# A change to a kernel

A Trainium2 kernel in raw Bass. Each change is traced through the code before it is run; then its result is given, and at the end why.

## The inputs

From the reference program:

~~~python
kernel_name = 'mk_hybrid_d1_jaxref_r8_71bbf6'
~~~

The reference program's inputs, by name, type and shape:

~~~text
L0_attn_a_in_features: float32 [8, 512, 128]
L0_attn_a_w_q: float32 [1024, 128]
L0_attn_a_w_k: float32 [1024, 128]
L0_attn_a_w_v: float32 [1024, 128]
L0_attn_a_w_o: float32 [128, 1024]
L0_attn_b_Wq: float32 [16, 128, 64]
L0_attn_b_Wk: float32 [16, 128, 64]
L0_attn_b_Wv: float32 [16, 128, 64]
L0_attn_b_Wo: float32 [1024, 128]
L0_attn_b_gamma: float32 [128]
L0_attn_b_beta: float32 [128]
L0_ffn_Win: float32 [128, 64]
L0_ffn_bin_: float32 [64]
L0_ffn_W1: float32 [64, 16]
L0_ffn_b1: float32 [64, 16]
L0_ffn_W2: float32 [64, 16]
L0_ffn_b2: float32 [64]
L0_ffn_Wout: float32 [64, 128]
L0_ffn_bout: float32 [128]
~~~

## The kernel

This version passes the check below. Parts that the changes do not touch are left out, as marked.

~~~python
from contextlib import ExitStack
import concourse.bass as bass
from concourse import mybir
F32 = mybir.dt.float32
F32R = mybir.dt.float32r
F16 = mybir.dt.float16
BF16 = mybir.dt.bfloat16
ALU = mybir.AluOpType
ACT = mybir.ActivationFunctionType
AX = mybir.AxisListType
P = 128
MASKED = -3.0e38
LN_EPS = 1e-5
LN_B_EPS = 1e-3
TINY = 1e-30
UNIT_ROWS = [(0, 1), (2,), (3,)]
NU = len(UNIT_ROWS)
SCORE_AT = {0: 0, 1: 256, 2: 0, 3: 0}
SCORE_N = {0: 256, 1: 256, 2: 384, 3: 512}
def unit_blocks(u):
    return [(i, j) for i in UNIT_ROWS[u] for j in range(i + 1)]
def hybrid_kernel(nc, x_in, a_wq, a_wk, a_wv, a_wo, b_wq, b_wk, b_wv, b_wo, gamma, beta,
                  f_win, f_bin, f_w1, f_b1, f_w2, f_b2, f_wout, f_bout, out):
    B, S, D = x_in.shape
    H, _, E = b_wq.shape
    O = a_wq.shape[0]
    M, INNER = f_w1.shape
    QB = S // P
    NT = B * QB
    OC = O // P
    HP = H // 2
    PAIRS = B * HP
    J = INNER // 2
    SLOTS = 2 * HP
    assert D == P and S == 4 * P and 2 * E == P and 2 * M == P and H * E == O
    with ExitStack() as ctx:
        def sb(name, shape, dt=F32):
            return ctx.enter_context(nc.sbuf_tensor(name, shape, dt))
        sems = {}
        def sem(name):
            if name not in sems:
                sems[name] = ctx.enter_context(nc.semaphore(name))
            return sems[name]
        def wait(eng, name, count):
            if isinstance(count, int) and count <= 0:
                return
            eng.wait_ge(sem(name), count)
        bank = [ctx.enter_context(nc.psum_tensor(f"bank{i}", [P, 512], F32)) for i in range(8)]
# ... lines 49 to 57 left out
        bout_sb = sb("bout_sb", [P, P])
# ... lines 59 to 68 left out
        vo_a = sb("vo_a", [P, P])
# ... lines 70 to 79 left out
        x_sb = sb("x_sb", [P, NT, P])
        yt = sb("yt", [P, B * S])
        xt_hi = sb("xt_hi", [P, B * S], F32R)
        xt_lo = sb("xt_lo", [P, B * S], F32R)
        prob = [sb(f"prob{u}", [P, 512]) for u in range(NU)]
        prob_t_hi = [sb(f"prob_t_hi{u}", [P, 512], F16) for u in range(NU)]
        prob_t_lo = [sb(f"prob_t_lo{u}", [P, 512], F16) for u in range(NU)]
        def split_product(pe, dst, lhs_hi, lhs_lo, rhs_hi, rhs_lo, start=True, stop=True):
            pe.matmul(dst, lhs_hi, rhs_hi, start=start, stop=False)
            pe.matmul(dst, lhs_hi, rhs_lo, start=False, stop=False)
            return pe.matmul(dst, lhs_lo, rhs_hi, start=False, stop=stop)
        def scores(pe, dst, u, g_hi, g_lo, x_hi, x_lo, at):
            for i in UNIT_ROWS[u]:
                c, n = SCORE_AT[i], SCORE_N[i]
                split_product(pe, dst[:, c:c + n], g_hi[:, i * P:(i + 1) * P], g_lo[:, i * P:(i + 1) * P],
                              x_hi[:, bass.ds(at, n)], x_lo[:, bass.ds(at, n)], stop=False)
                last = pe.matmul(dst[:, c + i * P:c + (i + 1) * P], ident_bf[:, :], mask_bf[:, :],
                                 start=False, stop=True)
            return last
        def row_maxima(dve, src, u, neg_max):
            for i in UNIT_ROWS[u]:
                c = SCORE_AT[i]
                last = dve.tensor_reduce(neg_max[:, i:i + 1], src[:, c:c + (i + 1) * P], AX.X, ALU.max,
                                         negate=True)
            return last
        def exponentials(act, src, u, neg_max, sums):
            at = 0
            for i in UNIT_ROWS[u]:
                c, n = SCORE_AT[i], (i + 1) * P
                last = act.activation(prob[u][:, at:at + n], src[:, c:c + n], ACT.Exp,
                                      bias=neg_max[:, i:i + 1], accum_out=sums[:, i:i + 1])
                at += n
            return last
        def transposes(pe, dst, src, n):
            for k in range(n):
                last = pe.transpose(dst[:, k * P:(k + 1) * P], src[:, k * P:(k + 1) * P], ident[:, :])
            return last
        def weighted_values(pe, dst, u, v_hi, v_lo):
            k = 0
            for i, j in unit_blocks(u):
                blk = slice(k * P, (k + 1) * P)
                pe.matmul(dst(i), prob_t_hi[u][:, blk], v_hi(j), start=(j == 0), stop=False)
                pe.matmul(dst(i), prob_t_hi[u][:, blk], v_lo(j), start=False, stop=False)
                last = pe.matmul(dst(i), prob_t_lo[u][:, blk], v_hi(j), start=False, stop=(j == i))
                k += 1
            return last
        def prepare_loads_scalar(act):
            for dst, src in a_loads:
                act.dma_start(dst, src).then_inc(sem(LOADED_A), 16)
        def prepare_loads_sync(sp):
            for dst, src in b_loads:
                sp.dma_start(dst, src).then_inc(sem(LOADED_B), 16)
            sp.wait_ge(sem("b2_zeroed"), 1)
            for dst, src in f_loads:
                sp.dma_start(dst, src).then_inc(sem(LOADED_F), 16)
# ... lines 135 to 201 left out
        def prepare_vector(dve):
# ... lines 203 to 225 left out
                .then_inc(sem("vo_a"), 1)
# ... lines 227 to 236 left out
            dve.tensor_tensor(wv_b_lo[:, :], wv_b[:, :, :].rearrange("p h e -> p (h e)"), wv_b_hi[:, :].bitcast(F32),
                              ALU.subtract).then_inc(sem("wv_b_lo"), 1)
            dve.wait_ge(sem("wo_b_hi"), 1)
            dve.tensor_tensor(wo_b_parts[:, :, 1, :], wo_b[:, :, :], wo_b_parts[:, :, 0, :].bitcast(F32),
                              ALU.subtract).then_inc(sem("wo_b_lo"), 1)
        class Norm:
            def __init__(self, name, eps):
                self.name, self.eps = name, eps
                self.stats = sb(f"{name}_stats", [P, QB, 6])
                self.mean_var = sb(f"{name}_mean_var", [P, QB, 2])
                self.neg_mean = sb(f"{name}_neg_mean", [P, QB])
                self.var_eps = sb(f"{name}_var_eps", [P, QB])
                self.rstd = sb(f"{name}_rstd", [P, QB])
                self.y = sb(f"{name}_y", [P, QB, P])
                self.settle = sb(f"{name}_settle", [P, 2])
            def tokens(self):
                return self.y[:, :, :].rearrange("p a d -> p (a d)")
        def norm_statistics(dve, norm, src, n):
            for i in range(QB):
                last = dve.bn_stats(norm.stats[:, i, :], src(i))
            last.then_inc(sem(f"{norm.name}_st"), 1)
            wait(dve, f"{norm.name}_y", n)
            wait(dve, f"{norm.name}_st", n + 1)
            dve.memset(norm.settle[:, 0:1], 0.0)
            for i in range(QB):
                last = dve.bn_aggr(norm.mean_var[:, i, :], norm.stats[:, i, :])
            last.then_inc(sem(f"{norm.name}_mv"), 1)
        def norm_apply(pool, norm, src, n, free=()):
            name = norm.name
            wait(pool, f"{name}_mv", n + 1)
            pool.tensor_tensor(norm.neg_mean[:, :], norm.mean_var[:, :, 0], minus_one[:, :], ALU.mult)\
                .then_inc(sem(f"{name}_small"), 1)
            pool.tensor_tensor(norm.var_eps[:, :], norm.mean_var[:, :, 1], norm.eps[:, :], ALU.add)\
                .then_inc(sem(f"{name}_small"), 1)
            wait(pool, f"{name}_small", 3 * n + 2)
            pool.tensor_tensor(norm.rstd[:, :], norm.var_eps[:, :], rs_power[:, :], ALU.pow)\
                .then_inc(sem(f"{name}_small"), 1)
            for s, c in free:
                wait(pool, s, c)
            wait(pool, f"{name}_small", 3 * n + 3)
            pool.tensor_tensor(norm.settle[:, 1:2], minus_one[:, 0:1], minus_one[:, 0:1], ALU.mult)
            for i in range(QB):
                last = pool.tensor_scalar(norm.y[:, i, :], src(i), norm.neg_mean[:, i:i + 1], norm.rstd[:, i:i + 1],
                                          ALU.add, ALU.mult)
            last.then_inc(sem(f"{name}_y"), 1)
        ffn_norm = Norm("fn", ln_eps)
        ffn_x_hi = sb("ffn_x_hi", [P, S], F32R)
        ffn_x_lo = sb("ffn_x_lo", [P, S], F32R)
        ffn_s = sb("ffn_s", [P, S])
        ffn_g = sb("ffn_g", [P, S])
        ffn_xb = sb("ffn_xb", [P, QB, P])
        x_next = sb("x_next", [P, QB, P])
        x_attn = sb("x_attn", [P, QB, P])
        x_ffn = sb("x_ffn", [P, QB, P])
        x_done = sb("x_done", [P, QB, P])
        def seq(b):
            return bass.ds(b * QB, QB)
        def ffn_project_pe(pe, bk, n, before=()):
            wait(pe, f"fn_y", n + 1)
            for s, c in before:
                wait(pe, s, c)
            transposes(pe, bk, ffn_norm.tokens(), QB)\
                .then_inc(sem("f_xt_ps"), 1)
        def ffn_s_pe(pe, bk, n):
            wait(pe, "f_xt_lo", n + 1)
            split_product(pe, bk[:, :], win_hi[:, :], win_lo[:, :], ffn_x_hi[:, :], ffn_x_lo[:, :])\
                .then_inc(sem("f_s_ps"), 1)
        def ffn_out_pe(pe, bk, n):
            wait(pe, "f_add", J * n + J)
            for i in range(QB):
                last = pe.matmul(bk[:, i * P:(i + 1) * P], ffn_g[:, i * P:(i + 1) * P], wout2[:, :],
                                 start=True, stop=True)
            last.then_inc(sem("f_o_ps"), 1)
        def ffn_xhi_act(act, bk, n):
            wait(act, "f_xt_ps", n + 1)
            wait(act, "f_s_ps", n)
            act.copy(ffn_x_hi[:, :], bk[:, :]).then_inc(sem("f_xt_hi"), 1)
        def ffn_xlo_dve(dve, bk, n):
            wait(dve, "f_xt_hi", n + 1)
            dve.tensor_tensor(ffn_x_lo[:, :], bk[:, :], ffn_x_hi[:, :].bitcast(F32), ALU.subtract)\
                .then_inc(sem("f_xt_lo"), 1)
        def ffn_s_act(act, bk, n):
            wait(act, "f_s_ps", n + 1)
            wait(act, "f_relu", J * n)
            act.activation(ffn_s[:, :], bk[:, :], ACT.Identity, bias=bin_2[:, 0:1]).then_inc(sem("f_s"), 1)
        def ffn_relu_act(act, n, j):
            if j == 0:
                wait(act, "f_s", n + 1)
            wait(act, "f_add", J * n + max(j - RELUS + 1, 0))
            act.activation(ffn_relu[:, j % RELUS, :], ffn_s[:, :], ACT.Relu, bias=b1_2[:, j:j + 1],
                           scale=w1_2[:, j:j + 1]).then_inc(sem("f_relu"), 1)
        def ffn_add_dve(dve, n, j):
            wait(dve, "f_relu", J * n + j + 1)
            if j == 0:
                wait(dve, "f_o_ps", n)
                dve.tensor_scalar(ffn_g[:, :], ffn_relu[:, 0, :], w2_2[:, 0:1], b2_2[:, 0:1], ALU.mult, ALU.add)\
                    .then_inc(sem("f_add"), 1)
            else:
                wait(dve, "f_add", J * n + j)
                dve.scalar_tensor_tensor(out=ffn_g[:, :], in0=ffn_relu[:, j % RELUS, :], scalar=w2_2[:, j:j + 1],
                                         in1=ffn_g[:, :], op0=ALU.mult, op1=ALU.add)\
                    .then_inc(sem("f_add"), 1)
        def ffn_xb_pool(pool, n, x_written):
            wait(pool, "f_x2", n)
            wait(pool, *x_written)
            pool.tensor_tensor(ffn_xb[:, :, :], x_ffn[:, :, :], bout_sb[:, :].unsqueeze(1).broadcast_to([P, QB, P]), ALU.add)\
                .then_inc(sem("f_xb"), 1)
        def ffn_x_dve(dve, bk, n, free=()):
            wait(dve, "f_o_ps", n + 1)
            wait(dve, "f_xb", n + 1)
            wait(dve, "kept", 16 * n)
            for s, c in free:
                wait(dve, s, c)
            dve.tensor_tensor(x_done[:, :, :], bk[:, :].rearrange("p (a d) -> p a d", d=P), ffn_xb[:, :, :], ALU.add)\
                .then_inc(sem("f_x2"), 1)
        at_norm = Norm("at", ln_eps)
        b_norm = Norm("bn", ln_eps)
        at_x = sb("at_x", [P, S])
        at_x_hi = sb("at_x_hi", [P, S], F32R)
        at_x_lo = sb("at_x_lo", [P, S], F32R)
        at_g_hi = sb("at_g_hi", [P, S], F32R)
        at_g_lo = sb("at_g_lo", [P, S], F32R)
        at_v_hi = sb("at_v_hi", [P, QB, P], F16)
        at_v_lo = sb("at_v_lo", [P, QB, P], F16)
        at_neg_max = sb("at_neg_max", [P, QB])
        at_sum = sb("at_sum", [P, QB])
        at_rsum = sb("at_rsum", [P, QB])
        at_scale = sb("at_scale", [P, QB])
        SC, TR, GX, UO, FB = bank[0:3], bank[3:5], bank[5], bank[6], bank[7]
        def holds(step, first, last):
            return not isinstance(step, int) or first <= step <= last
        def front_parts(b):
            return (holds(b, -1, B - 2), holds(b, 0, B - 1), holds(b, 1, B), holds(b, 2, B + 1), holds(b, 3, B + 2))
        def front_sync(sp, b):
            if holds(b, 0, B - 1):
                wait(sp, "at_x2", b)
                sp.dma_start(x_attn[:, :, :], x_tiles[:, seq(b), :]).then_inc(sem("x_in"), 16)
            if holds(b, -2, B - 3):
                wait(sp, "at_y", b + 2)
                sp.dma_start(x_next[:, :, :], x_tiles[:, seq(b + 2), :]).then_inc(sem("x_next_in"), 16)
            if holds(b, 2, B + 1):
                wait(sp, "f_x2", b - 1)
                sp.dma_start(x_sb[:, seq(b - 2), :], x_done[:, :, :]).then_inc(sem("kept"), 16)
        def front_tensor(pe, b):
            norm, attn, ffn_1, ffn_2, turn = front_parts(b)
            if attn:
                wait(pe, "at_y", b + 1)
                wait(pe, "bn_xt_lo", b - 3)
                transposes(pe, GX, at_norm.tokens(), QB).then_inc(sem("at_xt_ps"), 1)
                wait(pe, "at_x", b + 1)
                wait(pe, "at_x2", b)
                for i in range(QB):
                    last = pe.matmul(UO[:, i * P:(i + 1) * P], at_x[:, i * P:(i + 1) * P], vo_a[:, :],
                                     start=True, stop=True)
                last.then_inc(sem("at_v_ps"), 1)
                wait(pe, "at_x_lo", b + 1)
                split_product(pe, GX[:, :], qk_a_hi[:, :], qk_a_lo[:, :], at_x_hi[:, :], at_x_lo[:, :])\
                    .then_inc(sem("at_g_ps"), 1)
                wait(pe, "at_g_lo", b + 1)
            for u in range(NU):
                if attn:
                    wait(pe, "at_p", NU * (b - 1) + u + 1)
                    scores(pe, SC[u], u, at_g_hi, at_g_lo, at_x_hi, at_x_lo, 0).then_inc(sem("at_s"), 1)
                if u == 1 and ffn_2:
                    ffn_out_pe(pe, FB, b - 2)
            if turn:
                wait(pe, "bn_y", b - 2)
                if not attn:
                    wait(pe, "at_g_lo", B)
                    wait(pe, "bn_xt_lo", b - 3)
                transposes(pe, GX, b_norm.tokens(), QB).then_inc(sem("bn_xt_ps"), 1)
            for u in range(NU):
                if attn:
                    wait(pe, "at_p", NU * b + u + 1)
                    wait(pe, "at_pt_lo", NU * b + (u - 1 if u == 2 else 0))
                    transposes(pe, TR[u % 2], prob[u], len(unit_blocks(u))).then_inc(sem("at_pt"), 1)
                if u == 0 and ffn_1:
                    ffn_project_pe(pe, FB, b - 1, before=[("f_x2", b - 1)])
            if ffn_1:
                ffn_s_pe(pe, FB, b - 1)
            if attn:
                wait(pe, "at_v_lo", b + 1)
                for u in range(NU):
                    wait(pe, "at_pt_lo", NU * b + u + 1)
                    weighted_values(pe, lambda i: UO[:, i * P:(i + 1) * P], u,
                                    lambda j: at_v_hi[:, j, :], lambda j: at_v_lo[:, j, :])\
                        .then_inc(sem("at_pv"), 1)
        def front_scalar(act, b):
            norm, attn, ffn_1, ffn_2, turn = front_parts(b)
            def relus(*js):
                for j in js:
                    if ffn_1 if j < J // 2 else ffn_2:
                        ffn_relu_act(act, b - 1 if j < J // 2 else b - 2, j)
            relus(4)
            if attn:
                wait(act, "at_xt_ps", b + 1)
                wait(act, "at_v_ps", b)
                act.copy(at_x[:, :], GX[:, :]).then_inc(sem("at_x"), 1)
                wait(act, "at_s", NU * b)
                act.copy(at_x_hi[:, :], GX[:, :]).then_inc(sem("at_x_hi"), 1)
            relus(5)
            if attn:
                wait(act, "at_v_ps", b + 1)
                act.copy(at_v_hi[:, :, :], UO[:, :]).then_inc(sem("at_v_hi"), 1)
            relus(6)
            if attn:
                wait(act, "at_g_ps", b + 1)
                act.copy(at_g_hi[:, :], GX[:, :]).then_inc(sem("at_g_hi"), 1)
            relus(7)
            for u in range(NU):
                if attn:
                    wait(act, "at_m", NU * b + u + 1)
                    if u == 0:
                        wait(act, "at_rsum", b)
                    exponentials(act, SC[u], u, at_neg_max, at_sum).then_inc(sem("at_p"), 1)
            if turn:
                wait(act, "bn_xt_ps", b - 2)
                act.copy(yt[:, bass.ds((b - 3) * S, S)], GX[:, :]).then_inc(sem("bn_yt"), 1)
                act.copy(xt_hi[:, bass.ds((b - 3) * S, S)], GX[:, :]).then_inc(sem("bn_xt_hi"), 1)
            for u in range(NU):
                if attn:
                    wait(act, "at_pt", NU * b + u + 1)
                    wait(act, "at_pv", NU * (b - 1) + u + 1)
                    w = len(unit_blocks(u)) * P
                    act.copy(prob_t_hi[u][:, 0:w], TR[u % 2][:, 0:w]).then_inc(sem("at_pt_hi"), 1)
                if u == 1 and ffn_1:
                    ffn_xhi_act(act, FB, b - 1)
            if ffn_1:
                ffn_s_act(act, FB, b - 1)
            relus(0, 1, 2, 3)
        def front_vector(dve, b):
            norm, attn, ffn_1, ffn_2, turn = front_parts(b)
            def adds(*js):
                for j in js:
                    if ffn_1 if j < J // 2 else ffn_2:
                        ffn_add_dve(dve, b - 1 if j < J // 2 else b - 2, j)
            if norm:
                wait(dve, "x_next_in", 16 * (b + 2))
                norm_statistics(dve, at_norm, lambda i: x_next[:, i, :], b + 1)
            if attn:
                wait(dve, "at_x_hi", b + 1)
                dve.tensor_tensor(at_x_lo[:, :], GX[:, :], at_x_hi[:, :].bitcast(F32), ALU.subtract)\
                    .then_inc(sem("at_x_lo"), 1)
            adds(4)
            if attn:
                wait(dve, "at_v_hi", b + 1)
                dve.tensor_tensor(at_v_lo[:, :, :], UO[:, :].rearrange("p (a d) -> p a d", d=P), at_v_hi[:, :, :],
                                  ALU.subtract).then_inc(sem("at_v_lo"), 1)
            adds(5)
            if attn:
                wait(dve, "at_g_hi", b + 1)
                dve.tensor_tensor(at_g_lo[:, :], GX[:, :], at_g_hi[:, :].bitcast(F32), ALU.subtract)\
                    .then_inc(sem("at_g_lo"), 1)
            adds(6, 7)
            for u in range(NU):
                if attn:
                    wait(dve, "at_s", NU * b + u + 1)
                    row_maxima(dve, SC[u], u, at_neg_max).then_inc(sem("at_m"), 1)
                if u == 1 and ffn_2:
                    ffn_x_dve(dve, FB, b - 2, free=[("bn_y", b - 2)])
            if ffn_2:
                wait(dve, "f_x2", b - 1)
                norm_statistics(dve, b_norm, lambda i: x_done[:, i, :], b - 2)
            for u in range(NU):
                if attn:
                    wait(dve, "at_pt_hi", NU * b + u + 1)
                    w = len(unit_blocks(u)) * P
                    dve.tensor_tensor(prob_t_lo[u][:, 0:w], TR[u % 2][:, 0:w], prob_t_hi[u][:, 0:w], ALU.subtract)\
                        .then_inc(sem("at_pt_lo"), 1)
                if u == 0 and turn:
                    wait(dve, "bn_xt_hi", b - 2)
                    dve.tensor_tensor(xt_lo[:, bass.ds((b - 3) * S, S)], GX[:, :],
                                      xt_hi[:, bass.ds((b - 3) * S, S)].bitcast(F32), ALU.subtract)\
                        .then_inc(sem("bn_xt_lo"), 1)
                if u == 1 and ffn_1:
                    ffn_xlo_dve(dve, FB, b - 1)
            if attn:
                wait(dve, "at_p", NU * b + NU)
                dve.reciprocal(at_rsum[:, :], at_sum[:, :]).then_inc(sem("at_rsum"), 1)
                wait(dve, "at_rsum", b + 1)
                dve.tensor_scalar(at_scale[:, :], at_rsum[:, :], scale_up[:, 0:1], None, ALU.mult)\
                    .then_inc(sem("at_scale"), 1)
            adds(0)
            if attn:
                wait(dve, "at_scale", b + 1)
                wait(dve, "at_pv", NU * b + NU)
                wait(dve, "x_in", 16 * (b + 1))
                wait(dve, "f_xb", b)
                for i in range(QB):
                    last = dve.scalar_tensor_tensor(out=x_ffn[:, i, :], in0=UO[:, i * P:(i + 1) * P],
                                                    scalar=at_scale[:, i:i + 1], in1=x_attn[:, i, :],
                                                    op0=ALU.mult, op1=ALU.add)
                last.then_inc(sem("at_x2"), 1)
                wait(dve, "at_x2", b + 1)
                norm_statistics(dve, ffn_norm, lambda i: x_ffn[:, i, :], b)
            adds(1, 2, 3)
        def front_gpsimd(pool, b):
            norm, attn, ffn_1, ffn_2, turn = front_parts(b)
            if norm:
                norm_apply(pool, at_norm, lambda i: x_next[:, i, :], b + 1, free=[("at_xt_ps", b + 1)])
            if ffn_2:
                norm_apply(pool, b_norm, lambda i: x_done[:, i, :], b - 2, free=[("bn_xt_ps", b - 2)])
            if ffn_1:
                ffn_xb_pool(pool, b - 1, ("at_x2", b))
            if attn:
                norm_apply(pool, ffn_norm, lambda i: x_ffn[:, i, :], b, free=[("f_xt_ps", b)])
        NS = 2 * NU
        staging = ExitStack()
        def staged(name, shape):
            return staging.enter_context(nc.sbuf_tensor(name, shape, F32))
# ... lines 547 to 559 left out
        LOADED_A, LOADED_B, LOADED_F = "load_a", "load_b", "load_f"
# ... lines 561 to 579 left out
        x_tiles = x_in.rearrange("b (n p) d -> p (b n) d", p=P)
        out_tiles = out.rearrange("b (n p) d -> p (b n) d", p=P)
        ALL_A, ALL_B, ALL_F = (16 * len(v) for v in (a_loads, b_loads, f_loads))
# ... lines 583 to 589 left out
        RELUS = 4
# ... lines 591 to 596 left out
        CT, GB, MB = bank[5], bank[6], bank[7]
        VSLICES = 2 * QB
        def lagged(t, s, lag):
            return (t, s - lag) if s >= lag else (t - 1, s - lag + NS)
        def exists(t):
            return not isinstance(t, int) or t >= 0
        def x_at(t):
            return t // HP * S
        def v_slot_at(t):
            return t % SLOTS * (QB * P)
        def v_dst(buf, k):
            whole = buf[:, :].rearrange("p (s r) -> p s r", r=QB * P)
            slot = k // VSLICES % 2 * HP + k % 2 * (HP // 2)
            return whole[:, bass.ds(slot, HP // 2), bass.ds(k % VSLICES // 2 * P, P)]
        def raw(ap):
            return ap.bitcast(F32)
        def keys_sync(sp, t, h):
            sp.dma_start(raw(qk_now[h][:, :, :]), raw(qk_b_parts[:, bass.ds((2 * t + h) % H, 1), :, :]))\
                .then_inc(sem(f"qk_in{h}"), 16)
        def values_sync(sp, k):
            wait(sp, "v_ps", k)
            at = k // 2 * P
            sp.dma_start(raw(xv_now[:, 0, :]), raw(xt_hi[:, bass.ds(at, P)])).then_inc(sem("xv_in"), 16)
            sp.dma_start(raw(xv_now[:, 1, :]), raw(xt_lo[:, bass.ds(at, P)])).then_inc(sem("xv_in"), 16)
        def values_tensor(pe, k, busy):
            wait(pe, "xv_in", 32 * (k + 1))
            wait(pe, *busy)
            half = bass.ds(k % 2 * 512, 512)
            split_product(pe, MB[:, :], xv_now[:, 0, :], xv_now[:, 1, :], wv_b_hi[:, half], wv_b_lo[:, half])\
                .then_inc(sem("v_ps"), 1)
        def values_scalar(act, k):
            wait(act, "v_ps", k + 1)
            act.copy(v_dst(v_hi, k), MB[:, :].rearrange("p (s c) -> p s c", c=P)).then_inc(sem("v_hi"), 1)
        def values_vector(dve, k):
            wait(dve, "v_hi", k + 1)
            dve.tensor_tensor(v_dst(v_lo, k), MB[:, :].rearrange("p (s c) -> p s c", c=P), v_dst(v_hi, k),
                              ALU.subtract).then_inc(sem("v_lo"), 1)
        def keys_tensor(pe, t, h):
            wait(pe, f"qk_in{h}", 16 * (t + 1))
            if h == 0:
                wait(pe, "g_lo1", t)
            else:
                wait(pe, "g_lo0", t + 1)
            split_product(pe, GB[:, :], qk_now[h][:, 0, :], qk_now[h][:, 1, :],
                          xt_hi[:, bass.ds(x_at(t), S)], xt_lo[:, bass.ds(x_at(t), S)])\
                .then_inc(sem(f"g_ps{h}"), 1)
        def keys_scalar(act, t, h):
            wait(act, f"g_ps{h}", t + 1)
            act.copy(g_hi[h][:, :], GB[:, :]).then_inc(sem(f"g_hi{h}"), 1)
        def keys_vector(dve, t, h):
            wait(dve, f"g_hi{h}", t + 1)
            dve.tensor_tensor(g_lo[h][:, :], GB[:, :], g_hi[h][:, :].bitcast(F32), ALU.subtract)\
                .then_inc(sem(f"g_lo{h}"), 1)
# ... lines 650 to 765 left out
        def output_vector(dve, t):
            wait(dve, "y_ps", t + 1)
            at = bass.ds(x_at(t), S)
            dve.tensor_tensor(yt[:, at], MB[:, :], yt[:, at], ALU.add).then_inc(sem("y_acc"), 1)
# ... lines 770 to 772 left out
        YB, FK = bank[0], bank[1]
        def back_sync(sp, b):
            if holds(b, 0, B - 1):
                wait(sp, "x_beta", b)
                wait(sp, "kept", 16 * B)
                sp.dma_start(x_attn[:, :, :], x_sb[:, seq(b), :]).then_inc(sem("x_in"), 16)
            if holds(b, 2, B + 1):
                wait(sp, "f_x2", B + b - 1)
                sp.dma_start(out_tiles[:, seq(b - 2), :], x_done[:, :, :]).then_inc(sem("kept"), 16)
        def back_tensor(pe, b):
            r = B + b - 2
            if holds(b, 2, B + 1):
                ffn_project_pe(pe, FK, r, before=[("f_x2", r)])
            if holds(b, 0, B - 1):
                wait(pe, "y_now", b + 1)
                wait(pe, "y_tok", b)
                transposes(pe, YB, y_now, QB).then_inc(sem("y_tok_ps"), 1)
            if holds(b, 2, B + 1):
                ffn_s_pe(pe, FK, r)
                ffn_out_pe(pe, FK, r)
# ... lines 793 to 806 left out
        def y_now_scalar(act, b):
            wait(act, "y_tok_ps", b)
            act.copy(y_now[:, :], yt[:, bass.ds(b * S, S)]).then_inc(sem("y_now"), 1)
        def back_vector(dve, b):
            r = B + b - 2
# ... lines 812 to 821 left out
            if holds(b, 1, B):
                wait(dve, "y_gb", b)
                wait(dve, "x_beta", b)
                wait(dve, "f_xb", B + b - 1)
                dve.tensor_tensor(x_ffn[:, :, :], y_gb[:, :, :], x_beta[:, :, :], ALU.add).then_inc(sem("y_x2"), 1)
                wait(dve, "y_x2", b)
                norm_statistics(dve, ffn_norm, lambda i: x_ffn[:, i, :], r + 1)
# ... lines 829 to 832 left out
        def back_gpsimd(pool, b):
# ... lines 834 to 838 left out
            if holds(b, 0, B - 1):
                wait(pool, "y_x2", b)
                wait(pool, "x_in", 16 * (B + b + 1))
                pool.tensor_tensor(x_beta[:, :, :], x_attn[:, :, :], beta_sb[:, :].unsqueeze(1).broadcast_to([P, QB, P]),
                                   ALU.add).then_inc(sem("x_beta"), 1)
            if holds(b, 1, B):
                ffn_xb_pool(pool, r + 1, ("y_x2", b))
        block = ctx.enter_context(nc.Block())
        def over_steps(eng, body, first, loop, last):
            for b in range(first, loop[0]):
                body(eng, b)
            with eng.Fori(*loop) as b:
                body(eng, b)
            for b in range(loop[1], last + 1):
                body(eng, b)
        def over_front(eng, body):
            over_steps(eng, body, -1, (4, B - 1), B + 2)
        def over_back(eng, body):
            over_steps(eng, body, 0, (2, B - 1), B + 1)
        def over_pairs(eng, body):
            body(eng, 0)
            body(eng, 1)
            with eng.Fori(2, PAIRS - HP) as t:
                body(eng, t)
            with eng.Fori(PAIRS - HP, PAIRS - 1) as t:
                body(eng, t, vslice=False)
            body(eng, PAIRS - 1, vslice=False, next_pair=False)
        @block.sync
        def _(sp):
            prepare_loads_sync(sp)
            sp.wait_ge(sem("qk_b_lo"), 4)
            for h in range(2):
                keys_sync(sp, 0, h)
            sp.wait_ge(sem("wo_b_lo"), 1)
            over_steps(sp, front_sync, -2, (3, B - 2), B + 2)
            wait(sp, "bn_xt_lo", B)
            with sp.Fori(0, VSLICES) as k:
                values_sync(sp, k)
            def body(sp, t, vslice=True, next_pair=True):
                if vslice:
                    values_sync(sp, t + VSLICES)
                if next_pair:
                    for h in range(2):
                        wait(sp, f"g_ps{h}", t + 1)
                        keys_sync(sp, t + 1, h)
                wait(sp, "y_ps", t)
                sp.dma_start(raw(wo_now[:, :, :]), raw(wo_b_parts[:, bass.ds(t % HP, 1), :, :]))\
                    .then_inc(sem("wo_in"), 16)
            over_pairs(sp, body)
            over_back(sp, back_sync)
            sp.wait_ge(sem("kept"), 16 * 2 * B)
        @block.gpsimd
        def _(pool):
            prepare_gpsimd(pool)
            pool.wait_ge(sem(LOADED_F), ALL_F)
            over_front(pool, front_gpsimd)
            over_back(pool, back_gpsimd)
        @block.tensor
        def _(pe):
            prepare_tensor(pe)
            pe.wait_ge(sem("qk_a_lo"), 1)
            pe.wait_ge(sem("vo_a"), 1)
            pe.wait_ge(sem("win_lo"), 1)
            pe.wait_ge(sem("qk_b_hi"), 4)
            over_front(pe, front_tensor)
            pe.wait_ge(sem("wv_b_lo"), 1)
            pe.wait_ge(sem("bn_xt_lo"), B)
            with pe.Fori(0, VSLICES) as k:
                values_tensor(pe, k, ("v_lo", k))
# ... lines 908 to 912 left out
        def _(act):
            prepare_loads_scalar(act)
            prepare_scalar(act)
            over_front(act, front_scalar)
            with act.Fori(0, VSLICES) as k:
                values_scalar(act, k)
            keys_scalar(act, 0, 0)
            over_pairs(act, heads_scalar)
            heads_scalar(act, PAIRS, fresh=False, vslice=False, next_pair=False)
            act.wait_ge(sem("y_acc"), PAIRS)
            y_now_scalar(act, 0)
            over_back(act, back_scalar)
        @block.vector
        def _(dve):
            prepare_vector(dve)
            over_front(dve, front_vector)
            with dve.Fori(0, VSLICES) as k:
                values_vector(dve, k)
            keys_vector(dve, 0, 0)
            over_pairs(dve, heads_vector)
            heads_vector(dve, PAIRS, fresh=False, vslice=False, next_pair=False)
            output_vector(dve, PAIRS - 1)
            over_back(dve, back_vector)
_INS = ['L0_attn_a_in_features', 'L0_attn_a_w_q', 'L0_attn_a_w_k', 'L0_attn_a_w_v', 'L0_attn_a_w_o',
# ... lines 937 to 939 left out
def kernel(**inputs):
# ... lines 941 to 945 left out
    for name in _INS:
        a = np.ascontiguousarray(inputs[name])
        arrays[f"in_{name}"] = a
        args.append(nc.dram_tensor(f"in_{name}", a.shape, mybir.dt.from_np(a.dtype), kind="ExternalInput").ap())
    shape = inputs[_INS[0]].shape
    args.append(nc.dram_tensor("out_x", shape, F32, kind="ExternalOutput").ap())
# ... lines 952 to 955 left out
~~~

## The check

Each version is built for the chip and then run in the instruction-level simulator with its race detector on. The run must end, and the outputs must be finite and agree with the reference within bounds. A version can fail by a data race, a semaphore race, a deadlock, NaN or inf, wrong values, a read of memory that it has not written, or a refusal by the build. The simulator fills memory that was never written with NaN and refuses most reads of bytes that still belong to an earlier tile. The race detector takes semaphore waits and drains, with what follows from them, as order. Queue order serves between TensorE's matmuls and transposes, except in the row-tile case below; on another engine it does not order a compute instruction's write after an earlier compute instruction's read, whatever the distance. It also counts as data races, when nothing orders them, two engines on one PSUM bank and 32-partition quadrant, reads included; two matmuls from different row tiles of one tiling mode into one bank and quadrant; and two Pool instructions in which different Q7 cores both read or both write the same 16 partitions, the cores being counted from each operand's start partition. A wait on an engine's compute instruction covers its earlier compute instructions. Most reads of SBUF or PSUM bytes last written under another tensor's name are refused, padding included.

## Change 1, to the kernel above

~~~diff
--- before.py
+++ after.py
@@ -284,7 +284,7 @@
         ffn_x_lo = sb("ffn_x_lo", [P, S], F32R)
         ffn_s = sb("ffn_s", [P, S])
         ffn_g = sb("ffn_g", [P, S])
-        ffn_xb = sb("ffn_xb", [P, QB, P])
+        ffn_xb = sb("ffn_xb", [P, 2 * QB, P])
         x_next = sb("x_next", [P, QB, P])
         x_attn = sb("x_attn", [P, QB, P])
         x_ffn = sb("x_ffn", [P, QB, P])
@@ -337,9 +337,9 @@
                                          in1=ffn_g[:, :], op0=ALU.mult, op1=ALU.add)\
                     .then_inc(sem("f_add"), 1)
         def ffn_xb_pool(pool, n, x_written):
-            wait(pool, "f_x2", n)
+            wait(pool, "f_x2", n - 1)
             wait(pool, *x_written)
-            pool.tensor_tensor(ffn_xb[:, :, :], x_ffn[:, :, :], bout_sb[:, :].unsqueeze(1).broadcast_to([P, QB, P]), ALU.add)\
+            pool.tensor_tensor(ffn_xb[:, bass.ds(n % 2 * QB, QB), :], x_ffn[:, :, :], bout_sb[:, :].unsqueeze(1).broadcast_to([P, QB, P]), ALU.add)\
                 .then_inc(sem("f_xb"), 1)
         def ffn_x_dve(dve, bk, n, free=()):
             wait(dve, "f_o_ps", n + 1)
@@ -347,7 +347,8 @@
             wait(dve, "kept", 16 * n)
             for s, c in free:
                 wait(dve, s, c)
-            dve.tensor_tensor(x_done[:, :, :], bk[:, :].rearrange("p (a d) -> p a d", d=P), ffn_xb[:, :, :], ALU.add)\
+            dve.tensor_tensor(x_done[:, :, :], bk[:, :].rearrange("p (a d) -> p a d", d=P), ffn_xb[:, bass.ds(n % 2 * QB, QB), :],
+                              ALU.add)\
                 .then_inc(sem("f_x2"), 1)
         at_norm = Norm("at", ln_eps)
         b_norm = Norm("bn", ln_eps)
@@ -356,168 +357,181 @@
         at_x_lo = sb("at_x_lo", [P, S], F32R)
         at_g_hi = sb("at_g_hi", [P, S], F32R)
         at_g_lo = sb("at_g_lo", [P, S], F32R)
-        at_v_hi = sb("at_v_hi", [P, QB, P], F16)
-        at_v_lo = sb("at_v_lo", [P, QB, P], F16)
+        at_v_hi = sb("at_v_hi", [P, 2 * S], F16)
+        at_v_lo = sb("at_v_lo", [P, 2 * S], F16)
         at_neg_max = sb("at_neg_max", [P, QB])
         at_sum = sb("at_sum", [P, QB])
         at_rsum = sb("at_rsum", [P, QB])
         at_scale = sb("at_scale", [P, QB])
         SC, TR, GX, UO, FB = bank[0:3], bank[3:5], bank[5], bank[6], bank[7]
+        def v_at(b):
+            return b % 2 * S
         def holds(step, first, last):
             return not isinstance(step, int) or first <= step <= last
         def front_parts(b):
-            return (holds(b, -1, B - 2), holds(b, 0, B - 1), holds(b, 1, B), holds(b, 2, B + 1), holds(b, 3, B + 2))
+            return (holds(b, -2, B - 3), holds(b, -1, B - 2), holds(b, 0, B - 1), holds(b, 1, B),
+                    holds(b, 2, B + 1), holds(b, 3, B + 2))
         def front_sync(sp, b):
+            if holds(b, -3, B - 4):
+                wait(sp, "at_y", b + 3)
+                sp.dma_start(x_next[:, :, :], x_tiles[:, seq(b + 3), :]).then_inc(sem("x_next_in"), 16)
             if holds(b, 0, B - 1):
                 wait(sp, "at_x2", b)
                 sp.dma_start(x_attn[:, :, :], x_tiles[:, seq(b), :]).then_inc(sem("x_in"), 16)
-            if holds(b, -2, B - 3):
-                wait(sp, "at_y", b + 2)
-                sp.dma_start(x_next[:, :, :], x_tiles[:, seq(b + 2), :]).then_inc(sem("x_next_in"), 16)
-            if holds(b, 2, B + 1):
-                wait(sp, "f_x2", b - 1)
-                sp.dma_start(x_sb[:, seq(b - 2), :], x_done[:, :, :]).then_inc(sem("kept"), 16)
+            if holds(b, 3, B + 2):
+                wait(sp, "f_x2", b - 2)
+                sp.dma_start(x_sb[:, seq(b - 3), :], x_done[:, :, :]).then_inc(sem("kept"), 16)
         def front_tensor(pe, b):
-            norm, attn, ffn_1, ffn_2, turn = front_parts(b)
-            if attn:
-                wait(pe, "at_y", b + 1)
-                wait(pe, "bn_xt_lo", b - 3)
+            norm, attn_1, attn_2, ffn_1, ffn_2, turn = front_parts(b)
+            if attn_2:
+                wait(pe, "at_g_lo", b + 1)
+                wait(pe, "at_v_lo", b + 1)
+                for u in range(NU):
+                    wait(pe, "at_p", NU * (b - 1) + u + 1)
+                    if u == 2:
+                        wait(pe, "f_s", b - 1)
+                    scores(pe, SC[u], u, at_g_hi, at_g_lo, at_x_hi, at_x_lo, 0).then_inc(sem("at_s"), 1)
+            if turn:
+                wait(pe, "bn_y", b - 2)
+                wait(pe, "at_x2", b if attn_2 else B)
+                if not attn_2:
+                    wait(pe, "bn_xt_lo", b - 3)
+                transposes(pe, UO, b_norm.tokens(), QB).then_inc(sem("bn_xt_ps"), 1)
+            if attn_2:
+                wait(pe, "at_p", NU * b + 1)
+                transposes(pe, TR[0], prob[0], len(unit_blocks(0))).then_inc(sem("at_pt"), 1)
+            if attn_1:
+                wait(pe, "at_y", b + 2)
                 transposes(pe, GX, at_norm.tokens(), QB).then_inc(sem("at_xt_ps"), 1)
-                wait(pe, "at_x", b + 1)
-                wait(pe, "at_x2", b)
+            if attn_2:
+                wait(pe, "at_p", NU * b + 2)
+                transposes(pe, TR[1], prob[1], len(unit_blocks(1))).then_inc(sem("at_pt"), 1)
+                wait(pe, "at_p", NU * b + 3)
+                wait(pe, "at_pt_lo", NU * b + 1)
+                transposes(pe, TR[0], prob[2], len(unit_blocks(2))).then_inc(sem("at_pt"), 1)
+            if attn_1:
+                wait(pe, "at_x", b + 2)
+                wait(pe, "at_p", NU * b + 1)
                 for i in range(QB):
-                    last = pe.matmul(UO[:, i * P:(i + 1) * P], at_x[:, i * P:(i + 1) * P], vo_a[:, :],
+                    last = pe.matmul(SC[0][:, i * P:(i + 1) * P], at_x[:, i * P:(i + 1) * P], vo_a[:, :],
                                      start=True, stop=True)
                 last.then_inc(sem("at_v_ps"), 1)
-                wait(pe, "at_x_lo", b + 1)
+                wait(pe, "at_x_lo", b + 2)
                 split_product(pe, GX[:, :], qk_a_hi[:, :], qk_a_lo[:, :], at_x_hi[:, :], at_x_lo[:, :])\
                     .then_inc(sem("at_g_ps"), 1)
-                wait(pe, "at_g_lo", b + 1)
             for u in range(NU):
-                if attn:
-                    wait(pe, "at_p", NU * (b - 1) + u + 1)
-                    scores(pe, SC[u], u, at_g_hi, at_g_lo, at_x_hi, at_x_lo, 0).then_inc(sem("at_s"), 1)
-                if u == 1 and ffn_2:
-                    ffn_out_pe(pe, FB, b - 2)
-            if turn:
-                wait(pe, "bn_y", b - 2)
-                if not attn:
-                    wait(pe, "at_g_lo", B)
-                    wait(pe, "bn_xt_lo", b - 3)
-                transposes(pe, GX, b_norm.tokens(), QB).then_inc(sem("bn_xt_ps"), 1)
+                if attn_2:
+                    wait(pe, "at_pt_lo", NU * b + u + 1)
+                    if u == 0:
+                        wait(pe, "bn_xt_lo", b - 2)
+                    at = v_at(b)
+                    weighted_values(pe, lambda i: UO[:, i * P:(i + 1) * P], u,
+                                    lambda j: at_v_hi[:, bass.ds(at + j * P, P)],
+                                    lambda j: at_v_lo[:, bass.ds(at + j * P, P)])\
+                        .then_inc(sem("at_pv"), 1)
+                if u == 1 and ffn_1:
+                    ffn_project_pe(pe, SC[2], b - 1, before=[("at_p", NU * (b + 1)) if attn_2 else ("f_s", b - 1)])
+            if ffn_2:
+                ffn_out_pe(pe, FB, b - 2)
+            if ffn_1:
+                ffn_s_pe(pe, SC[2], b - 1)
+        def front_scalar(act, b):
+            norm, attn_1, attn_2, ffn_1, ffn_2, turn = front_parts(b)
+            def relus(*js):
+                if ffn_2:
+                    for j in js:
+                        ffn_relu_act(act, b - 2, j)
+            def prob_t_scalar(u):
+                if attn_2:
+                    wait(act, "at_pt", NU * b + u + 1)
+                    wait(act, "at_pv", NU * (b - 1) + u + 1)
+                    w = len(unit_blocks(u)) * P
+                    act.copy(prob_t_hi[u][:, 0:w], TR[u % 2][:, 0:w]).then_inc(sem("at_pt_hi"), 1)
             for u in range(NU):
-                if attn:
-                    wait(pe, "at_p", NU * b + u + 1)
-                    wait(pe, "at_pt_lo", NU * b + (u - 1 if u == 2 else 0))
-                    transposes(pe, TR[u % 2], prob[u], len(unit_blocks(u))).then_inc(sem("at_pt"), 1)
-                if u == 0 and ffn_1:
-                    ffn_project_pe(pe, FB, b - 1, before=[("f_x2", b - 1)])
-            if ffn_1:
-                ffn_s_pe(pe, FB, b - 1)
-            if attn:
-                wait(pe, "at_v_lo", b + 1)
-                for u in range(NU):
-                    wait(pe, "at_pt_lo", NU * b + u + 1)
-                    weighted_values(pe, lambda i: UO[:, i * P:(i + 1) * P], u,
-                                    lambda j: at_v_hi[:, j, :], lambda j: at_v_lo[:, j, :])\
-                        .then_inc(sem("at_pv"), 1)
-        def front_scalar(act, b):
-            norm, attn, ffn_1, ffn_2, turn = front_parts(b)
-            def relus(*js):
-                for j in js:
-                    if ffn_1 if j < J // 2 else ffn_2:
-                        ffn_relu_act(act, b - 1 if j < J // 2 else b - 2, j)
-            relus(4)
-            if attn:
-                wait(act, "at_xt_ps", b + 1)
-                wait(act, "at_v_ps", b)
-                act.copy(at_x[:, :], GX[:, :]).then_inc(sem("at_x"), 1)
-                wait(act, "at_s", NU * b)
-                act.copy(at_x_hi[:, :], GX[:, :]).then_inc(sem("at_x_hi"), 1)
-            relus(5)
-            if attn:
-                wait(act, "at_v_ps", b + 1)
-                act.copy(at_v_hi[:, :, :], UO[:, :]).then_inc(sem("at_v_hi"), 1)
-            relus(6)
-            if attn:
-                wait(act, "at_g_ps", b + 1)
-                act.copy(at_g_hi[:, :], GX[:, :]).then_inc(sem("at_g_hi"), 1)
-            relus(7)
-            for u in range(NU):
-                if attn:
+                relus(u)
+                if attn_2:
                     wait(act, "at_m", NU * b + u + 1)
                     if u == 0:
                         wait(act, "at_rsum", b)
                     exponentials(act, SC[u], u, at_neg_max, at_sum).then_inc(sem("at_p"), 1)
             if turn:
                 wait(act, "bn_xt_ps", b - 2)
-                act.copy(yt[:, bass.ds((b - 3) * S, S)], GX[:, :]).then_inc(sem("bn_yt"), 1)
-                act.copy(xt_hi[:, bass.ds((b - 3) * S, S)], GX[:, :]).then_inc(sem("bn_xt_hi"), 1)
-            for u in range(NU):
-                if attn:
-                    wait(act, "at_pt", NU * b + u + 1)
-                    wait(act, "at_pv", NU * (b - 1) + u + 1)
-                    w = len(unit_blocks(u)) * P
-                    act.copy(prob_t_hi[u][:, 0:w], TR[u % 2][:, 0:w]).then_inc(sem("at_pt_hi"), 1)
-                if u == 1 and ffn_1:
-                    ffn_xhi_act(act, FB, b - 1)
+                act.copy(yt[:, bass.ds((b - 3) * S, S)], UO[:, :]).then_inc(sem("bn_yt"), 1)
+                act.copy(xt_hi[:, bass.ds((b - 3) * S, S)], UO[:, :]).then_inc(sem("bn_xt_hi"), 1)
+            prob_t_scalar(0)
+            relus(3)
+            if attn_1:
+                wait(act, "at_xt_ps", b + 2)
+                wait(act, "at_v_ps", b + 1)
+                act.copy(at_x[:, :], GX[:, :]).then_inc(sem("at_x"), 1)
+                wait(act, "at_s", NU * (b + 1))
+                act.copy(at_x_hi[:, :], GX[:, :]).then_inc(sem("at_x_hi"), 1)
+            prob_t_scalar(1)
+            prob_t_scalar(2)
+            relus(4)
+            if attn_1:
+                wait(act, "at_v_ps", b + 2)
+                wait(act, "at_pv", NU * b)
+                act.copy(at_v_hi[:, bass.ds(v_at(b + 1), S)], SC[0][:, :]).then_inc(sem("at_v_hi"), 1)
+                wait(act, "at_g_ps", b + 2)
+                act.copy(at_g_hi[:, :], GX[:, :]).then_inc(sem("at_g_hi"), 1)
+            relus(5)
             if ffn_1:
-                ffn_s_act(act, FB, b - 1)
-            relus(0, 1, 2, 3)
+                ffn_xhi_act(act, SC[2], b - 1)
+            relus(6, 7)
+            if ffn_1:
+                ffn_s_act(act, SC[2], b - 1)
         def front_vector(dve, b):
-            norm, attn, ffn_1, ffn_2, turn = front_parts(b)
+            norm, attn_1, attn_2, ffn_1, ffn_2, turn = front_parts(b)
             def adds(*js):
-                for j in js:
-                    if ffn_1 if j < J // 2 else ffn_2:
-                        ffn_add_dve(dve, b - 1 if j < J // 2 else b - 2, j)
-            if norm:
-                wait(dve, "x_next_in", 16 * (b + 2))
-                norm_statistics(dve, at_norm, lambda i: x_next[:, i, :], b + 1)
-            if attn:
-                wait(dve, "at_x_hi", b + 1)
-                dve.tensor_tensor(at_x_lo[:, :], GX[:, :], at_x_hi[:, :].bitcast(F32), ALU.subtract)\
-                    .then_inc(sem("at_x_lo"), 1)
-            adds(4)
-            if attn:
-                wait(dve, "at_v_hi", b + 1)
-                dve.tensor_tensor(at_v_lo[:, :, :], UO[:, :].rearrange("p (a d) -> p a d", d=P), at_v_hi[:, :, :],
-                                  ALU.subtract).then_inc(sem("at_v_lo"), 1)
-            adds(5)
-            if attn:
-                wait(dve, "at_g_hi", b + 1)
-                dve.tensor_tensor(at_g_lo[:, :], GX[:, :], at_g_hi[:, :].bitcast(F32), ALU.subtract)\
-                    .then_inc(sem("at_g_lo"), 1)
-            adds(6, 7)
-            for u in range(NU):
-                if attn:
-                    wait(dve, "at_s", NU * b + u + 1)
-                    row_maxima(dve, SC[u], u, at_neg_max).then_inc(sem("at_m"), 1)
-                if u == 1 and ffn_2:
-                    ffn_x_dve(dve, FB, b - 2, free=[("bn_y", b - 2)])
-            if ffn_2:
-                wait(dve, "f_x2", b - 1)
-                norm_statistics(dve, b_norm, lambda i: x_done[:, i, :], b - 2)
-            for u in range(NU):
-                if attn:
+                if ffn_2:
+                    for j in js:
+                        ffn_add_dve(dve, b - 2, j)
+            def prob_t_vector(u):
+                if attn_2:
                     wait(dve, "at_pt_hi", NU * b + u + 1)
                     w = len(unit_blocks(u)) * P
                     dve.tensor_tensor(prob_t_lo[u][:, 0:w], TR[u % 2][:, 0:w], prob_t_hi[u][:, 0:w], ALU.subtract)\
                         .then_inc(sem("at_pt_lo"), 1)
-                if u == 0 and turn:
-                    wait(dve, "bn_xt_hi", b - 2)
-                    dve.tensor_tensor(xt_lo[:, bass.ds((b - 3) * S, S)], GX[:, :],
-                                      xt_hi[:, bass.ds((b - 3) * S, S)].bitcast(F32), ALU.subtract)\
-                        .then_inc(sem("bn_xt_lo"), 1)
-                if u == 1 and ffn_1:
-                    ffn_xlo_dve(dve, FB, b - 1)
-            if attn:
+            for u in range(NU):
+                if attn_2:
+                    wait(dve, "at_s", NU * b + u + 1)
+                    row_maxima(dve, SC[u], u, at_neg_max).then_inc(sem("at_m"), 1)
+                adds(u)
+            if turn:
+                wait(dve, "bn_xt_hi", b - 2)
+                dve.tensor_tensor(xt_lo[:, bass.ds((b - 3) * S, S)], UO[:, :],
+                                  xt_hi[:, bass.ds((b - 3) * S, S)].bitcast(F32), ALU.subtract)\
+                    .then_inc(sem("bn_xt_lo"), 1)
+            prob_t_vector(0)
+            adds(3)
+            if attn_1:
+                wait(dve, "at_x_hi", b + 2)
+                dve.tensor_tensor(at_x_lo[:, :], GX[:, :], at_x_hi[:, :].bitcast(F32), ALU.subtract)\
+                    .then_inc(sem("at_x_lo"), 1)
+            prob_t_vector(1)
+            prob_t_vector(2)
+            adds(4)
+            if attn_1:
+                wait(dve, "at_v_hi", b + 2)
+                dve.tensor_tensor(at_v_lo[:, bass.ds(v_at(b + 1), S)], SC[0][:, :],
+                                  at_v_hi[:, bass.ds(v_at(b + 1), S)], ALU.subtract).then_inc(sem("at_v_lo"), 1)
+                wait(dve, "at_g_hi", b + 2)
+                dve.tensor_tensor(at_g_lo[:, :], GX[:, :], at_g_hi[:, :].bitcast(F32), ALU.subtract)\
+                    .then_inc(sem("at_g_lo"), 1)
+            adds(5)
+            if norm:
+                wait(dve, "x_next_in", 16 * (b + 3))
+                norm_statistics(dve, at_norm, lambda i: x_next[:, i, :], b + 2)
+            if ffn_1:
+                ffn_xlo_dve(dve, SC[2], b - 1)
+            adds(6, 7)
+            if attn_2:
                 wait(dve, "at_p", NU * b + NU)
                 dve.reciprocal(at_rsum[:, :], at_sum[:, :]).then_inc(sem("at_rsum"), 1)
                 wait(dve, "at_rsum", b + 1)
                 dve.tensor_scalar(at_scale[:, :], at_rsum[:, :], scale_up[:, 0:1], None, ALU.mult)\
                     .then_inc(sem("at_scale"), 1)
-            adds(0)
-            if attn:
                 wait(dve, "at_scale", b + 1)
                 wait(dve, "at_pv", NU * b + NU)
                 wait(dve, "x_in", 16 * (b + 1))
@@ -529,17 +543,20 @@
                 last.then_inc(sem("at_x2"), 1)
                 wait(dve, "at_x2", b + 1)
                 norm_statistics(dve, ffn_norm, lambda i: x_ffn[:, i, :], b)
-            adds(1, 2, 3)
+            if ffn_2:
+                ffn_x_dve(dve, FB, b - 2, free=[("bn_y", b - 2)])
+                wait(dve, "f_x2", b - 1)
+                norm_statistics(dve, b_norm, lambda i: x_done[:, i, :], b - 2)
         def front_gpsimd(pool, b):
-            norm, attn, ffn_1, ffn_2, turn = front_parts(b)
+            norm, attn_1, attn_2, ffn_1, ffn_2, turn = front_parts(b)
+            if ffn_1:
+                ffn_xb_pool(pool, b - 1, ("at_x2", b))
             if norm:
-                norm_apply(pool, at_norm, lambda i: x_next[:, i, :], b + 1, free=[("at_xt_ps", b + 1)])
+                norm_apply(pool, at_norm, lambda i: x_next[:, i, :], b + 2, free=[("at_xt_ps", b + 2)])
+            if attn_2:
+                norm_apply(pool, ffn_norm, lambda i: x_ffn[:, i, :], b, free=[("f_xt_ps", b)])
             if ffn_2:
                 norm_apply(pool, b_norm, lambda i: x_done[:, i, :], b - 2, free=[("bn_xt_ps", b - 2)])
-            if ffn_1:
-                ffn_xb_pool(pool, b - 1, ("at_x2", b))
-            if attn:
-                norm_apply(pool, ffn_norm, lambda i: x_ffn[:, i, :], b, free=[("f_xt_ps", b)])
         NS = 2 * NU
         staging = ExitStack()
         def staged(name, shape):
@@ -852,7 +869,7 @@
             for b in range(loop[1], last + 1):
                 body(eng, b)
         def over_front(eng, body):
-            over_steps(eng, body, -1, (4, B - 1), B + 2)
+            over_steps(eng, body, -2, (3, B - 2), B + 2)
         def over_back(eng, body):
             over_steps(eng, body, 0, (2, B - 1), B + 1)
         def over_pairs(eng, body):
@@ -870,7 +887,7 @@
             for h in range(2):
                 keys_sync(sp, 0, h)
             sp.wait_ge(sem("wo_b_lo"), 1)
-            over_steps(sp, front_sync, -2, (3, B - 2), B + 2)
+            over_steps(sp, front_sync, -3, (3, B - 3), B + 2)
             wait(sp, "bn_xt_lo", B)
             with sp.Fori(0, VSLICES) as k:
                 values_sync(sp, k)
~~~

### Trace

1. Diff in order, without judgement.
- `ffn_xb` becomes `[P, 2*QB, P]`. `ffn_xb_pool` and `ffn_x_dve` use slot `n % 2`, and the pool wait becomes `f_x2 >= n-1`.
- `at_v_hi` and `at_v_lo` become `[P, 2*S]`, indexed by `v_at(b)`.
- `front_parts` splits attention: `attn_1` handles tile b+1 and `attn_2` tile b. `norm` moves one step earlier.
- `front_sync`: `x_next` load of b+3 goes first, and the store of `x_done` is now b-3.
- `front_tensor`: V goes to SC[0] (bank 0), the turn to UO (bank 6), FFN project and s to SC[2] (bank 2). FB (bank 7) keeps only the FFN output.
- `front_scalar`, `front_vector` and `front_gpsimd` are reordered. All eight relus and adds now belong to n = b-2.
- Loop bounds: front -2, (3, B-2), B+2; sync -3, (3, B-3), B+2.

2. `ffn_xb`. Write n=0 and n=1 wait for nothing on `f_x2`. Write n=2 goes to slot 0 and waits `f_x2 >= 1`, which is the read n=0 of slot 0. Read n waits `f_xb >= n+1`. A middle trip, n=5, waits `f_x2 >= 4`, that is read n=3, same slot. The back phase calls the same helpers with n continuing from B, so parity continues. `x_ffn` rewriting at step b waits `f_xb >= b`. That pool instruction follows the step b-1 ffn `norm_apply`, which reads `x_ffn`. Ordered.

3. `x_next` and at_norm. Sync b=-3 loads seq 0 (`x_next_in`=16). Step -2 statistics have n=0 and wait 16*(b+3)=16. Sync -2 waits `at_y >= 1` and loads seq 1. Step 5 uses tile 7, waits 128, and that load waited `at_y >= 7`. `bn_stats` writes `stats` before the `_y` wait inside `norm_statistics`. Can it overtake the earlier `bn_aggr`? The load it waits for needed `at_y >= b+2`, which follows `at_mv` of the preceding tile. For bn the preceding `free` bn_y wait serves, and for fn the `f_xb >= b` wait. No gap.

4. GX, bank 5. Step -1: transposes after `at_y >= 1`. ACT copies `at_x` and `at_x_hi`, DVE subtracts, PE waits `at_x_lo >= 1` and writes g, then ACT and DVE read g. Step 0: PE first waits `at_g_lo >= 1`, so the next transpose follows both reads. `at_x_hi` for tile b+1 waits `at_s >= 3(b+1)`, all scores of tile b. `at_x_lo` follows through `at_x_hi`. `at_g_hi` follows `at_g_ps`, later on PE than the scores; the Trainium skill's TensorE page has matmuls start and complete in program order. `at_x` waits `at_v_ps >= b+1`. Every overwrite is guarded.

5. SC[0], bank 0. The V matmul at step b waits `at_p >= 3b+1`, the exponential of unit 0, itself after the row maximum. The next scores, those of step b+1, wait `at_v_lo >= b+2`. Question: at step -1 the `at_p` count is -2 and is skipped, so could unseen preparation still read bank 0? PE waited `at_y >= 1`, which needs DVE statistics issued after `prepare_vector`, and `at_x >= 1`, issued after `prepare_scalar`. Both engines' earlier reads are covered.

6. SC[2], bank 2. Scores of step b wait `f_s >= b-1` for u=2, the last read of FFN n=b-2 from step b-1; at b=1 the count is 0, and no FFN has used the bank. Projection waits `at_p >= 3(b+1)`. At b=B, with no attn_2, it waits `f_s >= B-1`. `ffn_s_pe` waits `f_xt_lo`, after both copies. No conflict.

7. UO, bank 6. The turn at b>=3 waits `at_x2 >= b`. Weighted values wait `bn_xt_lo >= b-2`, covering ACT's two copies through `bn_xt_hi`. For b=1 and 2 there is no turn, so the removed `at_x2` wait is a suspicion: `UO` was read by DVE at step b-1. PE waits `at_pt_lo >= 3b+1`, a DVE instruction issued after that read, and such a wait covers earlier ones. The tail: b=B waits `at_x2 >= B` and `bn_xt_lo >= B-3`, the count left by step B-1. That closes the suspicion.

8. FB, bank 7. `ffn_out_pe` has no `f_x2` wait. It waits `f_add >= J*n+J`; those adds follow `ffn_x_dve` n-1 on DVE. After the front, `values_tensor` writes bank 7 after `bn_xt_lo >= B`, later on DVE than the last FB read. Good.

9. TR and prob. TR[0] at step b follows `at_pt_lo >= 3b`, waited in the previous step's last weighted values; unit 2 waits `3b+1`. TR[1] is covered likewise. `prob[u]` rewriting passes through `at_m` and `at_s`, after the earlier transposes. `prob_t_hi` waits `at_pv`, and `prob_t_lo` follows it.

10. V halves. Step -1 writes offset 0 (tile 0), step 0 writes offset 512 (tile 1), step 1 writes offset 0 after `at_pv >= 3`, tile 0's readers. Tile b reads `b % 2 * S` after `at_v_lo >= b+1`. The fp16 matmul operands take register offsets within 1024 columns; `xt_hi` already feeds matmuls with register offsets. Both ACT and DVE read SC[0] in turn through `at_v_hi`.

11. FFN order. The code has J=8 as the relu list reaches 7, and RELUS=4. Relu 4 waits add 0, relu 7 waits add 3; all these adds precede on DVE without needing a later relu. `ffn_s_act` n=b-1 waits `f_relu >= 8(b-1)`, reached by relus 6 and 7 just before. Adds 6 and 7 follow `ffn_xlo_dve`, which needs projection; PE issues projection before `ffn_out_pe`. No cycle.

12. Whole step for deadlock, b=5. PE needs `at_g_lo` 6, `at_v_lo` 6, `bn_y` 3 and `at_x2` 5, all from step 4. `at_y` 7 comes from pool step 4, whose free wait `at_xt_ps` 6 is PE step 4. Sync step 4 waits `at_y` 7, from pool step 4, whose statistics come on DVE before the `x_in` wait. `f_xb` 5 is pool's first work and needs `at_x2` 5 and `f_x2` 3. `kept` 48 comes from the sync store after `f_x2` 3, before DVE's `ffn_x_dve` n=3. It drains.

13. Bounds and ends. Inside (3, B-2) all six parts hold; inside (3, B-3) all three sync parts hold. Stores run b=3..B+2, giving `kept` 16B, as back_sync expects. The split needs B of at least 7. SBUF grows 4 KiB per partition, and the total cannot be formed. back_vector, back_scalar, back_gpsimd and the head bodies are partly left out, so another use of `ffn_xb` is not visible.

14. Weighing. No race, cycle or unwritten read follows from the printed lines. The riskiest new access is weighted values into UO at b=1 and 2 without an `at_x2` wait, closed by `wait(pe, "at_pt_lo", NU * b + u + 1)`. The next is V in SC[0], closed by the `at_p` and `at_v_lo` waits. The remaining doubts are space and the size of B. The forecast is a pass.

Verdict before the run: it passes the check (chance of passing: 85 in 100).

### Result

The version passed the check.

## Why change 1 passed

A near version failed with a data race:

~~~text
PsumBankConflict: PSUM bank conflict (core 0): PE WRITE(bank2) and the earlier Activation READ(bank2) both use PSUM bank 2, partitions 0-31, and nothing orders them: the earlier instruction is Activation instruction #179 and engine PE is only synchronized with Activation instructions through #178.
Prior Instruction I-3071 : ACT Activation wait:S[f_relu]>=48 out=[dt.float32@ffn_s_set:[[512, 128], [1, 512]]] in=[dt.float32@bank2_set:[[512, 128], [1, 512]], dt.float32@bin_2_set:[[1, 128], [1, 1]], 1, 0] func=ActivationFunctionType.Identity  update:S[f_s]++1
[cut]
~~~

From that version to this one:

~~~diff
--- before.py
+++ after.py
@@ -431,5 +431,5 @@
                         .then_inc(sem("at_pv"), 1)
                 if u == 1 and ffn_1:
-                    ffn_project_pe(pe, SC[2], b - 1, before=[("at_p", NU * (b + 1) if attn_2 else NU * B)])
+                    ffn_project_pe(pe, SC[2], b - 1, before=[("at_p", NU * (b + 1)) if attn_2 else ("f_s", b - 1)])
             if ffn_2:
                 ffn_out_pe(pe, FB, b - 2)
~~~

The easiest place to break is the first tail step, b = B, where bank 2 is handed from one FFN round to the next. `ffn_s_act(act, SC[2], b - 1)` reads bank 2 last in each step.

While `attn_2` holds, the next PE write there is the u = 2 scores. They follow `wait(pe, "f_s", b - 1)`, so the later projection is ordered too. At b = B there are no scores, and `ffn_project_pe` is the first PE write to bank 2. Its `("f_s", b - 1)` wait is the only printed line ordering it after ACT's read of round B-2.

The near version waited `("at_p", NU * B)` there. ACT issues those exponentials before `ffn_s_act` in step B-1, so that count does not cover the read. The message names this Identity activation: `S[f_relu]>=48` is J*n with J = 8, so n = 6, which as n = B-2 gives B = 8. PE is synchronized only through #178, one instruction short of #179.

The rule comes from the stated check and the message: a wait on an engine's compute instruction covers its earlier compute instructions, not later ones. The Trainium skill's PSUM page makes two engines on one bank and quadrant at once a real collision, so the near version is also a chip hazard. The passing version's silicon behaviour is not run.

The trace in hindsight. The forecast was right. Step 6 decided it: "At b=B, with no attn_2, it waits `f_s >= B-1`" is exactly the wait the near version lacked, and with B = 8 it is 7, met by the read of n = 6. Step 6 did not say why the loop's score wait fails to carry over, and step 14 ranked other accesses as riskiest.

Step 13's open doubts, space and the size of B, are settled: the build accepted the growth of 4 KiB per partition, and the message implies B = 8. Step 2's back-phase use, step 5's preparation and step 13 lean partly on left-out lines; the pass shows no fault there in the simulator.

To carry over. When a PSUM bank is shared by two pipeline stages and one stage drops out in the tail, check that waits or drains, with what follows from them, still order the remaining writer after the bank's last reader; a wait for an earlier instruction on that reader's engine does not.
